# A change to a kernel

A Trainium2 kernel in raw Bass. Each change is traced through the code before it is run; then its result is given, and at the end why.

## The inputs

From the reference program:

~~~python
kernel_name = 'mk_perceiver_d1_seqx_r4_9c2898'
~~~

The reference program's inputs, by name, type and shape:

~~~text
x: float32 [16, 64, 1024]
ctx_4096: float32 [16, 1024, 1024]
L0_xattn_x1_scale: float32 [1]
L0_xattn_x1_zp: float32 [1]
L0_xattn_x2_scale: float32 [1]
L0_xattn_x2_zp: float32 [1]
L0_attn_Wqkv: float32 [1024, 1088]
L0_attn_Wo: float32 [1024, 1024]
L0_ffn_weight: float32 [1024, 1024]
L0_ffn_bias: float32 [1024]
L0_ffn_gate_w: float32 [8, 1024]
L0_ffn_in_channel_scale: float32 [8, 1024]
L0_ffn_out_channel_scale: float32 [8, 1024]
~~~

## The kernel

This version passes the check below. Parts that the changes do not touch are left out, as marked.

~~~python
from contextlib import ExitStack
import numpy as np
import concourse.bass as bass
from concourse import mybir
F32 = mybir.dt.float32
F16 = mybir.dt.float16
BF16 = mybir.dt.bfloat16
U8 = mybir.dt.uint8
FP8 = mybir.dt.float8e4
I16 = mybir.dt.int16
I32 = mybir.dt.int32
ALU = mybir.AluOpType
ACT = mybir.ActivationFunctionType
AX = mybir.AxisListType
P = 128
B, S, H = 16, 64, 1024
TILES = B * S // P
NH, D = 32, 32
NQKV = NH * D + 2 * D
KT = H // P
E = 8
HALF = 512
# ... lines 23 to 33 left out
def bias_factors():
    base = 2.0 ** (-2.0 ** (-(np.log2(NH) - 3)))
    slopes = (base ** np.arange(1, NH + 1, dtype=np.float64)).astype(np.float32)
    slopes = slopes.reshape(2, 2, 2, 2, 2).transpose(2, 0, 3, 1, 4).reshape(2, NH // 2)
    pos = np.arange(S, dtype=np.float32)
    d = pos[None, :] - pos[:, None]
    mask = np.where(d <= 0, np.float32(0), np.float32(NEG_INF)).astype(np.float32)
    return np.concatenate([np.repeat(slopes, S, axis=0), np.tile(d, (2, 1)), np.tile(mask, (2, 1))], axis=1)
class Step:
# ... lines 43 to 45 left out
    def is_step(self, *steps):
        return self.i in steps
# ... lines 48 to 67 left out
class Chain:
    def __init__(self, e, sem):
        self.e, self.sem, self.n = e, sem, 0
    def link(self, ins):
        ins.then_inc(self.sem, 1)
        self.n += 1
        self.e.wait_ge(self.sem, self.n)
# ... lines 75 to 86 left out
def build(nc, x, context, wqkv, wo, w_t, bias, quant_in, small_in, scales_in, out):
    ctx = ExitStack()
    with ctx:
        def sb(name, shape, dt):
            return ctx.enter_context(nc.sbuf_tensor(name, shape, dt))
        def sem(name):
            return ctx.enter_context(nc.semaphore(name))
        Wqkv = [sb(f"Wqkv_{p}", [P, KT, NQKV], F16) for p in ("hi", "lo")]
# ... lines 95 to 100 left out
        alibi_sb = sb("alibi_sb", [P, NH // 2 * S], F32)
        bias_sb = sb("bias_sb", [P, H], F32)
        small_sb = sb("small_sb", [P, 4 + KT * E + NH // 2 + 2 * S], F32)
        gate_sb = small_sb[:, 4:4 + KT * E].rearrange("p (k e) -> p k e", e=E)
        bias_parts = small_sb[:, 4 + KT * E:]
        slopes_sb, dist_sb, mask_sb = bias_parts[:, 0:NH // 2], bias_parts[:, NH // 2:NH // 2 + S], bias_parts[:, NH // 2 + S:]
        sign_sb, lower_sb, pair_sb = small_sb[0:4 * E, 0:1], small_sb[0:4 * E, 1:2], small_sb[:, 2:4]
# ... lines 108 to 110 left out
        ident_h = sb("ident_h", [P, P], F16)
        zfrac = sb("zfrac", [P, 3, S], BF16)
# ... lines 113 to 134 left out
        qT = [sb(f"qT_{p}", [P, 2, KT, S], F16) for p in ("hi", "lo")]
        kbd = [sb(f"kbd_{p}", [P, 2, 2 * S], F16) for p in ("hi", "lo")]
        vbd = [[sb(f"vbd{k}_{p}", [P, 2, 2 * D], F16) for p in ("hi", "lo")] for k in range(2)]
        Pr = sb("Pr", [P, 2, NH // 2 * S], F32)
        PT = [sb(f"PT_{p}", [P, 2, HALF], F16) for p in ("hi", "lo")]
# ... lines 140 to 151 left out
        C = ctx.enter_context(nc.psum_tensor("C", [P, 2, HALF], F32))
        T = ctx.enter_context(nc.psum_tensor("T", [P, 2, HALF], F32))
        R = ctx.enter_context(nc.psum_tensor("R", [P, 4, HALF], F32))
        s_quant = sem("s_quant")
        s_const = sem("s_const")
        s_alibi = sem("s_alibi")
# ... lines 158 to 167 left out
        s_whi = sem("s_whi")
# ... lines 169 to 212 left out
        s_is = sem("s_is")
        s_xs = sem("s_xs")
# ... lines 215 to 231 left out
        wt_v = w_t.rearrange("(k p) n -> p k n", p=P)
        def uses(t, c):
            return t * 2 + c // RING + (2 if t > 1 else 0)
        def weight_uses(kind):
            return uses(1, ITEMS - 1) + {"wo": 1, "ffn": 2}[kind]
        def weight_piece(k):
            return ring[:, k, :].rearrange("p (k n) -> p k n", k=2)
        def piece(t, h, b):
            return t * 4 + 2 * h + b
        def heads(h, b):
            return Pr[:, b, h * HALF:(h + 1) * HALF]
        def by_head(h, b):
            return heads(h, b).rearrange("p (g k) -> p g k", k=S)
        def of_heads(h, b):
            return mx[:, b, 8 * h:8 * h + 8]
        def to_heads(h, b):
            return of_heads(h, b).unsqueeze(2).broadcast_to([P, 8, S])
        def scores_to(t, h):
            return R[:, 2:4, :] if t < 2 and h == 1 else R[:, 0:2, :]
# ... lines 251 to 257 left out
        def project_to(m, n):
            return C[:, 1 - n, :] if m == 0 else R[:, n, :]
        def query_to(i, n):
            return C[:, 1 - n, :] if i == 1 else R[:, 2 + n, :]
        def ffn_to(t, n):
            return C[:, n, :] if t == TILES - 2 else R[:, 2 + n, :]
        last_sums = (R[:, 2, :], C[:, 0, 0:HALF // 2], C[:, 1, 0:HALF // 2])
        last_cols = (slice(0, HALF), slice(HALF, 3 * HALF // 2), slice(3 * HALF // 2, H))
        last_rows = (slice(0, 2), slice(2, 4), slice(4, KT))
        def last_scales(c):
            return R[:, 3, :] if c == 2 else T[:, Step(TILES).bank(f"is{c}"), 0:HALF // 2]
        block = ctx.enter_context(nc.Block())
        @block.sync
        def _(e):
            def load_piece(slot, use, dst, src):
                at_least(e, s_rf[slot], use)
                e.dma_start(dst, src).then_inc(s_ld[slot], 16)
            def load_context(t, first, count):
                for c in range(first, first + count):
                    pair, b = divmod(c, 2)
                    src = ctx_v[t * 2 + b:t * 2 + b + 1, :, 2 * pair:2 * pair + 2, :]
                    load_piece(c % RING, uses(t, c),
                               ring[:, c % RING, :].rearrange("p (k n) -> p k n", k=2),
                               src.rearrange("o p k n -> (o p) k n"))
            def turn_over(t):
                e.wait_ge(s_a, t + 1)
                at_least(e, s_ctx, t * 4)
                e.dma_start_transpose(out=aT[:, :, :], in_=a16[:, :]).then_inc(s_aT, 16)
            e.dma_start(quant[:, :], quant_in).then_inc(s_quant, 16)
            def loads(t):
                load_context(t, 0, 4)
                if t == 0:
                    e.dma_start(X[1][:, :], x_v[1]).then_inc(s_x[1], 16)
                load_context(t, 4, 2)
                if t == 1:
                    e.wait_ge(s_prep, 3)
                    e.dma_start(X[2][:, :], x_v[2]).then_inc(s_x[0], 16)
                if t == 3:
                    turn_over(t)
# ... lines 297 to 303 stand in the diff
            loads(0)
            for k in range(KT):
                e.dma_start(wqkv_raw[k], wqkv_v[:, k, :]).then_inc(s_lw[k], 16)
# ... lines 307 to 319 stand in the diff
            for t in range(3, TILES):
                loads(t)
            def store(t, cols):
                e.dma_start(out_v[t, :, cols], X[t % XBUFS][:, cols]).then_inc(s_out, 16)
            e.wait_ge(s_y, (TILES - 1) * 2)
            store(TILES - 2, slice(0, H))
            for n in range(2):
                e.wait_ge(s_y, (TILES - 1) * 2 + n + 1)
                store(TILES - 1, last_cols[n])
            e.wait_ge(s_end, 1)
            store(TILES - 1, last_cols[2])
            e.wait_ge(s_out, 16 * (TILES + 2))
        dq = 1.0 / (C_W * C_LN)
        @block.gpsimd
        def _(e):
            chain = Chain(e, s_pool)
            link = chain.link
            e.memset(rs[:, 3:4], 0.0).then_inc(s_warm, 1)
            e.memset(bfill[:, BRING * H // 2:], BASE_PAIR).then_inc(s_fill, 1)
            for m in (ident, ident_h):
                link(e.memset(m[:, :], 0.0))
                link(e.affine_select(out=m[:, :], in_=m[:, :], compare_op=ALU.not_equal,
                                     fill=1.0, base=0, pattern=[[-1, P]], channel_multiplier=1))
            for hi, lo in vbd:
                link(e.memset(hi[:, :, :], 0.0))
                link(e.memset(lo[:, :, :], 0.0))
            for k, value in enumerate((-0.5, EPS)):
                link(e.memset(consts[:, k:k + 1], value))
            e.nop().then_inc(s_init, 1)
            def inv_std(k, t):
                e.wait_ge(s_st[k], t + 1)
                link(e.tensor_tensor(rstd[k][:, 0:1], mv[k][:, 1:2], consts[:, 1:2], ALU.add))
                e.tensor_tensor(rstd[k][:, 1:2], rstd[k][:, 0:1], consts[:, 0:1], ALU.pow)\
                    .then_inc(s_rstd[k], 1)
            def with_row_sum(t):
                e.wait_ge(s_row, t + 1)
                x_t = X[t % XBUFS]
                e.tensor_tensor(x_t[:, :], x_t[:, :], rowsum[:, 1:2].broadcast_to([P, H]), ALU.add)\
                    .then_inc(s_xc, 1)
            def with_bias(m):
                if m == 0:
                    e.wait_ge(s_bias, 16)
                e.wait_ge(s_xl2, m + 1 + (m == TILES - 1))
                x_m = X[m % XBUFS]
                e.tensor_tensor(x_m[:, :], x_m[:, :], bias_sb[:, :], ALU.add).then_inc(s_x2b, 1)
            def total(t, n):
                cols, x_t = slice(n * HALF, (n + 1) * HALF), X[t % XBUFS]
                e.wait_ge(s_fe, t * 2 + n + 1)
                if n == 0:
                    e.wait_ge(s_x2b, t + 1)
                e.tensor_tensor(x_t[:, cols], x_t[:, cols], XL[:, cols], ALU.add).then_inc(s_y, 1)
# ... lines 371 to 384 stand in the diff
                inv_std(0, 1)
# ... lines 386 to 392 stand in the diff
                inv_std(0, 2)
                subtract_max(e, 0, 1, 0)
                subtract_max(e, 0, 1, 1)
                normalize(0, 0, 0)
                normalize(0, 0, 1)
# ... lines 398 to 404 stand in the diff
                normalize(1, 0, 1)
                subtract_max(e, 1, 1, 0)
                subtract_max(e, 1, 1, 1)
# ... lines 408 to 413 stand in the diff
                inv_std(1, 2)
                total(0, 0)
                total(0, 1)
            def opening(s):
                m = s.i - 1
                subtract_max(e, m, 1, 1)
                normalize(m, 1, 0)
                normalize(m, 1, 1)
                with_bias(s.i - 2)
                total(s.i - 2, 0)
                inv_std(1, s.i)
                if s.next:
                    inv_std(0, s.i + 1)
                total(s.i - 2, 1)
            def burst(s):
                if not s.is_step(2):
                    inv_std(2, s.i - 1)
                if s.next:
                    with_row_sum(s.i + 1)
# ... lines 433 to 435 left out
            def tail(s, last):
# ... lines 437 to 446 left out
                for n in range(2):
                    cols = last_cols[n]
                    e.wait_ge(s_fe, t * 2 + n + 1)
                    e.tensor_tensor(x_t[:, cols], x_t[:, cols], XL[:, cols], ALU.add).then_inc(s_y, 1)
            run_steps(entry, step_0, step_1, opening, burst, tail)
        @block.scalar
        def _(e):
            def hi_part(dst, src, scale, done):
                e.activation(dst, src, ACT.Identity, scale=scale).then_inc(done, 1)
            def load_x(t):
                if t < XBUFS:
                    e.wait_ge(s_prep, 3)
                else:
                    e.wait_ge(s_out, 16 * (t - XBUFS + 1))
                e.dma_start(X[t % XBUFS][:, :], x_v[t]).then_inc(s_x[t % 2], 16)
            def conv(t, c):
                slot, use = c % RING, uses(t, c)
                e.wait_ge(s_ld[slot], (use + 1) * 16)
                before = (t - 1) * 4 + 4 if c < 2 else (t - 1) * 4 + c // 2 + 1
                at_least(e, s_ctx, before if c < BRING else t * 4 + 1)
                e.activation(b8[:, c % BRING, :], ring[:, slot, :], ACT.Identity, scale=qR2,
                             bias=qZ2).then_inc(s_rf[slot], 1)
            def wqkv_hi(first, count):
                for k in range(first, first + count):
                    e.wait_ge(s_lw[k], 16)
                    e.activation(Wqkv[0][:, k, :], wqkv_raw[k], ACT.Identity, scale=C_W).then_inc(s_whi, 1)
            def wo_hi(k):
                e.wait_ge(s_ld[k], (weight_uses("wo") + 1) * 16)
                if k == 0:
                    e.wait_ge(s_wlo, KT)
                e.activation(Wo[0][:, 2 * k:2 * k + 2, :], weight_piece(k), ACT.Identity, scale=C_W)\
                    .then_inc(s_whi, 1)
            def sign(k):
                e.wait_ge(s_ld[k], (weight_uses("ffn") + 1) * 16)
                e.activation(sgn[:, 2 * k:2 * k + 2, :], weight_piece(k), ACT.Sign, scale=1.0,
                             saturate=False).then_inc(s_rf[k], 1)
            def exp(t, h, b):
                e.wait_ge(s_sub[b], t * 2 + h + 1)
                e.activation(heads(h, b), heads(h, b), ACT.Exp).then_inc(s_exp, 1)
            def outscale_copy(s):
# ... lines 487 to 491 left out
                e.activation(XL[:, :], R[:, 0:2, :].rearrange("p a n -> p (a n)"), ACT.Identity)\
# ... lines 493 to 503 left out
            def o_hi(s, h):
                m = s.i - 1
                e.wait_ge(s_pv, m * 4 + 2 * h + 2)
                at_least(e, s_wo, m * 2)
                e.activation(attT_half(0, h), T[:, s.bank(f"O{h}"), :]
                             .rearrange("p (b g t) -> p b g t", b=2, t=S),
                             ACT.Identity, scale=C_ATT).then_inc(s_ohi, 1)
# ... lines 511 to 516 left out
            def k_copy(s):
                e.wait_ge(s_kv, s.i + 1)
                at_least(e, s_Tk, s.i)
                e.activation(k_sb[:, :].rearrange("p (r d) -> p r d", r=4),
                             C[:, 0, 0:D].unsqueeze(1).broadcast_to([P, 4, D]), ACT.Identity,
                             scale=dq).then_inc(s_k, 1)
            def v_copy(s):
# ... lines 524 to 526 left out
                for b in range(2):
                    for h in range(2):
                        last = e.activation(hi[h * S:(h + 1) * S, b, h * D:(h + 1) * D],
                                            C[b * S:(b + 1) * S, 0, D:2 * D], ACT.Identity, scale=dq)
# ... lines 531 to 536 left out
            def q_hi(s, c):
                e.wait_ge(s_qT, s.i * 2 + c + 1)
                at_least(e, s_sc, s.i * 2)
                hi_part(qT[0][:, :, 4 * c:4 * c + 4, :].rearrange("p b g t -> p b (g t)"),
                        query_to(s.i, c).rearrange("p (b q) -> p b q", b=2), dq, s_qhi)
            def k_hi(s):
                e.wait_ge(s_Tk, s.i + 1)
                if s.is_step(0):
                    e.wait_ge(s_const, 16)
                at_least(e, s_sc, s.i * 2)
                for j in range(2):
                    last = e.activation(kbd[0][:, :, j * S:(j + 1) * S],
# ... lines 549 to 557 left out
            def router_exp(s):
                m = s.i - 1
                e.wait_ge(s_nmx, m + 1)
                e.activation(rt[:, E:2 * E], rl[:, 0:E], ACT.Exp, bias=rs[:, 0:1]).then_inc(s_rexp, 1)
            def rt_copy(s):
                m = s.i - 1
                e.wait_ge(s_rT, m + 1)
                at_least(e, s_os, m)
                hi_part(rT[:, :], T[0:4 * E, s.bank("rT"), :].bitcast(F16)[:, 0:P], 1.0,
                        s_free[s.bank("rT")])
            def xs_hi(s, c):
                m = s.i - 1
                e.wait_ge(s_xs, m * 2 + c + 1)
                if c == 0:
# ... lines 572 to 577 stand in the diff
            e.wait_ge(s_prep, 1)
            def entry():
                conv(0, 0)
                conv(0, 1)
                conv(0, 2)
                t0_copy(Step(-1))
                conv(0, 3)
                conv(0, 4)
                conv(0, 5)
            def step_0(s):
                conv(0, 6)
                wqkv_hi(0, 2)
                t0_copy(s)
                wqkv_hi(2, 2)
                t1_hi(s, 0)
                t1_hi(s, 1)
                wqkv_hi(4, 4)
                for c in range(3):
                    conv(1, c)
                k_copy(s)
                q_hi(s, 0)
                k_hi(s)
                q_hi(s, 1)
                v_copy(s)
                conv(1, 4)
# ... lines 603 to 647 stand in the diff
                t2_copy(s, 0)
                t2_copy(s, 1)
                conv(2, 5)
                router_exp(s)
                conv(2, 6)
                rt_copy(s)
                conv(2, 7)
                xs_hi(s, 0)
                xs_hi(s, 1)
                conv(3, 0)
                outscale_copy(ahead)
# ... lines 659 to 664 stand in the diff
                    load_x(s.i + 1)
                conv(s.i, 7)
                exp(m, 1, 0)
                pt_hi(s, 0, 0)
                pt_hi(s, 0, 1)
                exp(m, 1, 1)
                o_hi(s, 0)
                outscale_copy(s)
                if s.next:
                    conv(s.i + 1, 0)
                    conv(s.i + 1, 1)
                pt_hi(s, 1, 0)
                pt_hi(s, 1, 1)
                if s.next:
                    conv(s.i + 1, 2)
                o_hi(s, 1)
                t1_hi(s, 0)
                t1_hi(s, 1)
                if s.next:
                    conv(s.i + 1, 3)
                store(s)
            def burst(s):
                if s.next and not s.is_step(2):
                    conv(s.i + 1, 4)
                k_copy(s)
                v_copy(s)
# ... lines 691 to 715 stand in the diff
                t = TILES - 1
                exp(t, 1, 0)
                pt_hi(s, 0, 0)
                pt_hi(s, 0, 1)
                exp(t, 1, 1)
                outscale_copy(s)
                o_hi(s, 0)
                pt_hi(s, 1, 0)
                pt_hi(s, 1, 1)
                o_hi(s, 1)
                t2_copy(s, 0)
                t2_copy(s, 1)
                router_exp(s)
                rt_copy(s)
# ... lines 730 to 736 left out
        def _(e):
            chain = Chain(e, s_dve)
            link = chain.link
            def lo_part(dst, src, hi, scale, done):
                if scale == 1.0:
                    e.tensor_tensor(dst, src, hi, ALU.subtract).then_inc(done, 1)
                else:
                    e.scalar_tensor_tensor(dst, src, scale, hi, ALU.mult, ALU.subtract)\
# ... lines 745 to 747 left out
            link(e.reciprocal(qR2, qS2))
            link(e.tensor_scalar(qZ2s, qZ2, BASE, None, ALU.add))
            e.tensor_tensor(qS12, qS1, qS2, ALU.mult).then_inc(s_prep, 1)
            e.wait_ge(s_prep, 1)
            link(e.reciprocal(qR1, qS1))
            link(e.tensor_scalar(zi32[:, :], qZ1, 0.0, 255.0, ALU.max, ALU.min))
            link(e.tensor_copy(qZi, zi32[:, :]))
            link(e.tensor_tensor(qF, qZi, qZ1, ALU.subtract))
            link(e.tensor_scalar(zflag[:, :], qF, 0.0, None, ALU.not_equal))
            link(e.scalar_tensor_tensor(qC, qZ2s, -1.0, qS12, ALU.mult, ALU.mult))
            link(e.tensor_scalar(qKf, qF, float(H), None, ALU.mult))
            link(e.tensor_copy(zfrac[:, 0, :], qF.broadcast_to([P, S])))
            link(e.tensor_tensor(qT1, qF, zfrac[:, 0, 0:1], ALU.subtract))
            link(e.tensor_copy(zfrac[:, 1, :], qT1.broadcast_to([P, S])))
            link(e.tensor_tensor(qT2, qT1, zfrac[:, 1, 0:1], ALU.subtract))
            e.tensor_copy(zfrac[:, 2, :], qT2.broadcast_to([P, S])).then_inc(s_prep, 1)
            e.wait_ge(s_prep, 2)
            def wqkv_lo(first, count):
                for k in range(first, first + count):
                    e.wait_ge(s_whi, k + 1)
                    lo_part(Wqkv[1][:, k, :], wqkv_raw[k], Wqkv[0][:, k, :], C_W, s_wlo)
            def wo_lo(k):
# ... lines 770 to 775 stand in the diff
                    e.wait_ge(s_scales, 32)
                part, raw = scales[:, k, :], scales_raw[k]
                link(e.tensor_copy(part, raw))
                link(e.tensor_scalar(part, part, sign_sb, None, ALU.mult))
                last = e.scalar_tensor_tensor(part, raw, lower_sb, part, ALU.mult, ALU.add)
                if k == 0:
                    link(last)
                else:
                    last.then_inc(s_prep, 1)
            def conv(t, c):
                e.wait_ge(s_ld[c % RING], (uses(t, c) + 1) * 16)
                e.wait_ge(s_ctx, t * 4 + 1 if c >= BRING else (t - 1) * 4 + c // 2 + 1)
                e.tensor_scalar(b8[:, c % BRING, :], ring[:, c % RING, :], qR2, qZ2, ALU.mult, ALU.add)\
                    .then_inc(s_rf[c % RING], 1)
            def half_stats(k, src, h):
                link(e.bn_stats(st[k][:, h, :], src[:, h * HALF:(h + 1) * HALF]))
# ... lines 792 to 796 left out
            def norm(k, t, dst, src, ins_done):
                e.wait_ge(s_rstd[k], t + 1)
                ins = e.tensor_scalar(dst[:, :], src[:, :], mv[k][:, 0:1], rstd[k][:, 1:2],
                                      ALU.subtract, ALU.mult)
                ins_done(ins)
            def norm0_rows(t):
                at_least(e, s_T1, {0: 0, 1: 0, 2: 2}.get(t, 2 * t))
                e.wait_ge(s_rstd[0], t + 1)
                link(e.tensor_scalar(tok[:, :], x_in(t)[:, :], mv[0][:, 0:1], rstd[0][:, 1:2],
                                     ALU.subtract, ALU.mult))
                at_least(e, s_T0, min(t, 2))
                at_least(e, s_aT, 16 * (t - 2))
                link(e.tensor_scalar(aq, tok[:, :], qR1, qZ1, ALU.mult, ALU.add))
            def norm0_quant(t):
                link(e.tensor_scalar(aq, aq, 0.0, 255.0, ALU.max, ALU.min))
                at_least(e, s_xc, t)
                e.tensor_scalar(a16[:, :], aq, qZi, None, ALU.subtract, ALU.add,
                                accum_out=rowsum[:, 0:1]).then_inc(s_a, 1)
                e.wait_ge(s_a, t + 1)
                e.tensor_scalar(rowsum[:, 1:2], rowsum[:, 0:1], qKf, qC, ALU.add, ALU.mult)\
                    .then_inc(s_row, 1)
# ... lines 818 to 822 left out
            def x1(s):
# ... lines 824 to 826 left out
                e.scalar_tensor_tensor(src[:, :], C[:, :, :].rearrange("p a n -> p (a n)"), qS12,
                                       src[:, :], ALU.mult, ALU.add).then_inc(s_x1, 1)
# ... lines 829 to 839 left out
            def v_lo(s):
                e.wait_ge(s_vhi, s.i + 1)
                hi, lo = vbd[s.i % 2]
                for b in range(2):
                    for h in range(2):
                        at = (slice(h * S, (h + 1) * S), b, slice(h * D, (h + 1) * D))
                        last = e.scalar_tensor_tensor(lo[at], C[b * S:(b + 1) * S, 0, D:2 * D],
                                                      1.0 / (C_W * C_LN), hi[at],
                                                      ALU.mult, ALU.subtract)
# ... lines 849 to 853 left out
            def k_lo(s):
                bank = s.bank("Tk")
                e.wait_ge(s_khi, s.i + 1)
                for j in range(2):
                    at = (slice(None), slice(None), slice(j * S, (j + 1) * S))
                    last = e.scalar_tensor_tensor(kbd[1][at], T[:, bank, 0:P]
                                                  .rearrange("p (b k) -> p b k", b=2),
                                                  pair_sb[:, j:j + 1], kbd[0][at],
                                                  ALU.mult, ALU.subtract)
                last.then_inc(s_free[bank], 1)
            def scores_in(t, h, b):
                e.wait_ge(s_sc, t * 2 + h + 1)
                if piece(t, h, b) == 0:
                    e.wait_ge(s_alibi, 1)
                at_least(e, s_PT, piece(t - 1, h, b) + 1)
                rows, bias_rows = (r.rearrange("p (r c) -> p r c", r=2)
                                   for r in (heads(h, b), alibi_sb[:, h * HALF:(h + 1) * HALF]))
                e.scalar_tensor_tensor(rows, scores_to(t, h)[:, :, b * 256:(b + 1) * 256], SCALE, bias_rows,
                                       ALU.mult, ALU.add).then_inc(s_stt, 1)
# ... lines 873 to 875 left out
            def row_sum(t, h, b):
                e.wait_ge(s_exp, piece(t, h, b) + 1)
                link(e.tensor_reduce(of_heads(h, b), by_head(h, b), AX.X, ALU.add))
                e.reciprocal(of_heads(h, b), of_heads(h, b)).then_inc(s_rcp, 1)
# ... lines 880 to 883 left out
            def o_lo(s, h):
                bank = s.bank(f"O{h}")
                e.wait_ge(s_ohi, (s.i - 1) * 2 + h + 1)
                for b in range(2):
                    last = e.scalar_tensor_tensor(
                        attT_half(1, h)[:, b, :, :],
                        T[:, bank, b * 256:(b + 1) * 256].rearrange("p (g t) -> p g t", t=S),
                        C_ATT, attT_half(0, h)[:, b, :, :], ALU.mult, ALU.subtract)
                last.then_inc(s_free[bank], 1)
            def x2(s, n):
                m = s.i - 1
                x_m = X[m % XBUFS]
                e.wait_ge(s_wo, m * 2 + n + 1)
                cols = slice(n * HALF, (n + 1) * HALF)
                e.scalar_tensor_tensor(x_m[:, cols], project_to(m, n), 1.0 / (C_W * C_ATT), x_m[:, cols],
                                       ALU.mult, ALU.add).then_inc(s_x2, 1)
                e.wait_ge(s_x2, m * 2 + n + 1)
                if n == 0:
                    half_stats(2, x_m, 0)
                else:
                    stats(2, x_m, (1,))
            def last_norm2(m):
                e.wait_ge(s_T1, TILES * 2)
                e.wait_ge(s_rstd[2], m + 1)
                for n in range(2):
                    cols = slice(n * HALF, (n + 1) * HALF)
                    e.tensor_scalar(tok[:, cols], X[m % XBUFS][:, cols], mv[2][:, 0:1],
                                    rstd[2][:, 1:2], ALU.subtract, ALU.mult).then_inc(s_xl2, 1)
# ... lines 912 to 921 left out
            def router_probs(s):
                m = s.i - 1
                e.wait_ge(s_rexp, m + 1)
                link(e.tensor_reduce(rs[:, 1:2], rt[:, E:2 * E], AX.X, ALU.add))
                link(e.reciprocal(rs[:, 2:3], rs[:, 1:2]))
                link(e.tensor_scalar(rt[:, 2 * E:3 * E], rt[:, E:2 * E], rs[:, 2:3], None, ALU.mult))
                at_least(e, s_rT, m)
                r2 = rt[:, 2 * E:3 * E].unsqueeze(1).broadcast_to([P, 2, E])
                link(e.tensor_copy(rstack[:, 0:2, :], r2))
                e.tensor_tensor(rstack[:, 2:4, :], r2, rstack[:, 0:2, :], ALU.subtract)\
                    .then_inc(s_rst, 1)
            def xs(s, c):
# ... lines 934 to 936 left out
                e.scalar_tensor_tensor(rows, T[:, bank, :], C_XS, rows, ALU.mult, ALU.mult)\
# ... lines 938 to 942 left out
            def result(s, n):
                t = s.i - 2
                cols = slice(n * HALF, (n + 1) * HALF)
                e.wait_ge(s_ose, t + 1)
                e.wait_ge(s_ffn, t * 2 + n + 1)
                e.scalar_tensor_tensor(XL[:, cols], ffn_to(t, n), 1.0 / C_XS, XL[:, cols],
                                       ALU.mult, ALU.mult).then_inc(s_fe, 1)
            def last_xs(c):
                e.wait_ge(s_is, (TILES - 1) * 2 + c + 1)
                rows = ln2T[:, last_rows[c], :].rearrange("p k t -> p (k t)")
                e.scalar_tensor_tensor(rows, last_scales(c), C_XS, rows, ALU.mult, ALU.mult)                    .then_inc(s_xs, 1)
# ... lines 954 to 957 left out
            def last_result(n):
                cols = last_cols[n]
                e.wait_ge(s_ose, TILES)
                e.wait_ge(s_ffn, (TILES - 1) * 2 + n + 1)
                e.scalar_tensor_tensor(XL[:, cols], last_sums[n], 1.0 / C_XS, XL[:, cols],
                                       ALU.mult, ALU.mult).then_inc(s_fe, 1)
            def softmax_in(t, h):
                scores_in(t, h, 0)
                scores_in(t, h, 1)
                row_max(t, h, 0)
                if t > 1:
                    subtract_max(e, t, h, 0)
                row_max(t, h, 1)
            def entry():
# ... lines 972 to 977 stand in the diff
                scales_by_part(0)
                conv(0, 7)
                scales_by_part(1)
            def step_0(s):
                x1(s)
                norm1(s)
                wqkv_lo(0, 1)
                t1_lo(s, 0)
                t1_lo(s, 1)
                wqkv_lo(1, 7)
                conv(1, 3)
                q_lo(s, 0)
                k_lo(s)
                q_lo(s, 1)
                v_lo(s)
                softmax_in(0, 0)
            def step_1(s, ahead):
                stats0(2)
                softmax_in(0, 1)
                row_sum(0, 0, 0)
                row_sum(0, 0, 1)
                norm0_rows(2)
                x1(s)
                pt_lo(s, 0, 0)
# ... lines 1002 to 1016 stand in the diff
                q_lo(s, 0)
                wo_lo(3)
# ... lines 1019 to 1033 stand in the diff
                norm2(s)
                o_lo(ahead, 1)
                stats0(3)
                router_max(s)
                router_probs(s)
                xs(s, 0)
                xs(s, 1)
                xs_lo(s, 0)
                xs_lo(s, 1)
                x2(ahead, 0)
                x2(ahead, 1)
                x1(ahead)
                norm1(ahead)
                result(ahead, 0)
# ... lines 1048 to 1050 left out
            def opening(s):
                m = s.i - 1
                row_sum(m, 1, 0)
                pt_lo(s, 0, 0)
                pt_lo(s, 0, 1)
                row_sum(m, 1, 1)
# ... lines 1057 to 1068 left out
                x2(s, 0)
                x2(s, 1)
            def burst(s):
# ... lines 1072 to 1074 left out
                if s.next:
                    norm0_rows(s.i + 1)
                    norm0_quant(s.i + 1)
# ... lines 1078 to 1090 left out
                row_sum(s.i, 0, 0)
                row_sum(s.i, 0, 1)
                softmax_in(s.i, 1)
            def tail(s, last):
                t = TILES - 1
                row_sum(t, 1, 0)
                pt_lo(s, 0, 0)
                pt_lo(s, 0, 1)
                row_sum(t, 1, 1)
# ... lines 1100 to 1104 left out
                x2(s, 0)
                x2(s, 1)
# ... lines 1107 to 1121 left out
                e.tensor_tensor(x_t[:, cols], x_t[:, cols], XL[:, cols], ALU.add).then_inc(s_end, 1)
            run_steps(entry, step_0, step_1, opening, burst, tail)
        @block.tensor
        def _(e):
            e.wait_ge(s_init, 1)
            e.wait_ge(s_prep, 2)
            uneven = e.alloc_register("uneven")
            e.reg_load(uneven, zflag[0:1, 0:1])
            low, high = range(KT // 2), range(KT // 2, KT)
            def k_low(ks):
                return ks[0] == 0
            def bank_for(s, name):
                bank = s.bank(name)
                at_least(e, s_free[bank], s.turn(name))
                return bank
            def emptied(s, name):
                e.wait_ge(s_free[s.bank(name)], s.turn(name) + 1)
            def split_product(dst, lhs, rhs, first, last):
# ... lines 1140 to 1148 stand in the diff
                for k in range(KT):
                    at = slice(k * P, (k + 1) * P)
                    last = e.transpose(T[:, bank, :].bitcast(F16)[:, at], a16[:, at], ident_h[:, :])
                last.then_inc(s_T0, 1)
            def context(t, pair):
                if pair == 0:
                    if t < 2:
                        emptied(Step(t - 1), "T0")
                    else:
                        e.wait_ge(s_aT, 16 * (t - 1))
                    if t == 2:
                        e.wait_ge(s_x2, 2)
                    at_least(e, s_k, t)
                    at_least(e, s_v, t)
# ... lines 1163 to 1166 left out
                def products(k, lhs, first, last):
                    for n in range(2):
                        for b in range(2):
                            ins = e.matmul(C[b * S:(b + 1) * S, n, :], lhs(b),
                                           b16[:, (2 * pair + b) % BRING, k, n * HALF:(n + 1) * HALF],
                                           start=first, stop=last)
                    return ins
                def rows(k):
                    return lambda b: aT[:, 2 * pair + k, b * S:(b + 1) * S]
# ... lines 1176 to 1190 left out
            def kv(s, ks=range(KT)):
# ... lines 1192 to 1195 left out
                for k in ks:
                    if s.is_step(0):
                        e.wait_ge(s_wlo, k + 1)
                    last = split_product(C[:, 0, 0:2 * D], [t[:, k, :] for t in T16],
                                         [w[:, k, H:NQKV] for w in Wqkv], k == 0, k == KT - 1)
                if ks[-1] == KT - 1:
                    last.then_inc(s_kv, 1)
            def query(s, n, ks=range(KT)):
                if k_low(ks):
                    if s.is_step(1) and n == 1:
# ... lines 1206 to 1209 left out
                for k in ks:
                    rows = [t[:, k, :].rearrange("p (b t) -> p b t", b=2) for t in T16]
                    for g in range(4):
                        dst = query_to(s.i, n).rearrange("p (b g t) -> p g b t", b=2, t=S)[:, g]
                        at = (4 * n + g) * P
                        hi, lo = (w[:, k, at:at + P] for w in Wqkv)
# ... lines 1216 to 1258 left out
            def project(s, n, ks):
# ... lines 1260 to 1270 left out
                for k in ks:
                    if m == 0 and n == 0:
                        e.wait_ge(s_rf[k // 2], weight_uses("wo") + 1)
                    last = split_product(project_to(m, n), [t[:, k, :] for t in attT],
                                         [w[:, k, n * HALF:(n + 1) * HALF] for w in Wo],
# ... lines 1276 to 1298 left out
            def router_t(s):
                bank = bank_for(s, "rT")
                e.wait_ge(s_rst, s.i)
                e.transpose(T[0:4 * E, bank, :].bitcast(F16)[:, 0:P],
                            rstack[:, :, :].rearrange("p a e -> p (a e)"), ident_h[:, :])\
                    .then_inc(s_rT, 1)
            def inscale(s, c):
                bank = bank_for(s, f"is{c}")
                if c == 0:
                    emptied(s, "rT")
                    if s.is_step(1):
# ... lines 1310 to 1315 left out
            def outscale(s, n):
                if s.i <= TILES:
                    emptied(Step(s.i - 1), f"is{n}")
                if s.is_step(2):
# ... lines 1320 to 1324 left out
                ins = e.matmul(R[:, n, :], rT[:, :], outsc[:, n * HALF:(n + 1) * HALF],
# ... lines 1326 to 1328 left out
            def ffn(s, n, ks):
                if s.is_step(2) and n == 0 and k_low(ks):
# ... lines 1331 to 1335 left out
                for k in ks:
                    for part in range(2):
                        last = e.matmul(ffn_to(s.i - 2, n), XS[part][:, k, :],
                                        sgn[:, k, n * HALF:(n + 1) * HALF],
# ... lines 1340 to 1356 left out
                    e.wait_ge(s_fe, (TILES - 2) * 2 + n)
                for c in chunks:
                    e.wait_ge(s_xslo, c + 1)
                    for k in range(last_rows[c].start, last_rows[c].stop):
                        for part in range(2):
                            last = e.matmul(last_sums[n], XS[part][:, k, :], sgn[:, k, cols],
                                            start=k == 0 and part == 0, stop=k == KT - 1 and part == 1)
                if k == KT - 1:
                    last.then_inc(s_ffn, 1)
            def entry():
                t0(Step(-1))
                context(0, 0)
                context(0, 1)
            def step_0(s):
# ... lines 1371 to 1379 stand in the diff
                    if k < KT - 2:
                        query(s, 1, [k])
                tk(s)
                query(s, 1, range(KT - 2, KT))
                scores(s, 0)
                scores(s, 1)
                context(1, 0)
                context(1, 1)
            def step_1(s, ahead):
                context(1, 2)
# ... lines 1390 to 1398 stand in the diff
                query(s, 0, low[2:])
                tk(s)
                query(s, 0, high[:2])
                pt(s, 1, 0)
                pt(s, 1, 1)
                query(s, 0, high[2:])
                query(s, 1, low)
                pv(s, 1)
                scores(s, 0)
                query(s, 1, high)
                project(s, 0, low)
                scores(s, 1)
                project(s, 1, low)
                pt(ahead, 0, 0)
# ... lines 1413 to 1432 left out
                ffn(ahead, 0, low)
                outscale(ahead, 0)
                outscale(ahead, 1)
                ffn(ahead, 0, high)
                ffn(ahead, 1, low)
                t1(ahead)
                ffn(ahead, 1, high)
            def opening(s):
                context(s.i, 2)
                ffn(s, 0, low)
                pt(s, 0, 0)
                pt(s, 0, 1)
                ffn(s, 0, high)
# ... lines 1446 to 1449 left out
                ffn(s, 1, low)
# ... lines 1451 to 1455 left out
                ffn(s, 1, high)
# ... lines 1457 to 1459 left out
            def burst(s):
# ... lines 1461 to 1479 left out
                else:
                    ffn(Step(TILES), 0, low[:2])
                scores(s, 1)
            def tail(s, last):
                ffn(s, 0, low[2:])
                pt(s, 0, 0)
                ffn(s, 0, high[:1])
                pt(s, 0, 1)
                ffn(s, 0, high[1:])
                outscale(s, 0)
                outscale(s, 1)
                ffn(s, 1, low[:1])
                pv(s, 0)
                ffn(s, 1, low[1:])
                project(s, 0, low)
                pt(s, 1, 0)
                pt(s, 1, 1)
                project(s, 1, low)
                pv(s, 1)
                ffn(s, 1, high[:2])
# ... lines 1500 to 1516 stand in the diff
                    last_ffn(n, [1, 2])
            run_steps(entry, step_0, step_1, opening, burst, tail)
_INS = ["x", "ctx_4096", "L0_attn_Wqkv", "L0_attn_Wo", "L0_ffn_weight", "L0_ffn_bias"]
_SCALARS = ["L0_xattn_x1_scale", "L0_xattn_x1_zp", "L0_xattn_x2_scale", "L0_xattn_x2_zp"]
def small_table(gate_w):
    t = np.zeros((P, 4), np.float32)
    rows = np.arange(P)
    lower = rows[:4 * E] // E % 2
    t[:4 * E, 0] = 1 - 2 * lower
    t[:4 * E, 1] = lower
    t[:, 2] = rows // D % 2 == 0
    t[:, 3] = rows // D % 2 == 1
    gate = gate_w.T.reshape(KT, P, E).transpose(1, 0, 2).reshape(P, KT * E)
    return np.concatenate([t, gate, bias_factors()], axis=1).astype(np.float32)
def kernel(**inputs):
# ... lines 1532 to 1537 left out
    arrays["small_in"] = small_table(np.asarray(inputs["L0_ffn_gate_w"]))
# ... lines 1539 to 1544 left out
    out = nc.dram_tensor("out", (B, S, H), F32, kind="ExternalOutput").ap()
# ... lines 1546 to 1548 left out
~~~

## The check

Each version is built for the chip and then run in the instruction-level simulator with its race detector on. The run must end, and the outputs must be finite and agree with the reference within bounds. A version can fail by a data race, a semaphore race, a deadlock, NaN or inf, wrong values, a read of memory that it has not written, or a refusal by the build. The simulator fills memory that was never written with NaN and refuses most reads of bytes that still belong to an earlier tile.

## Change 1, to the kernel above

~~~diff
--- before.py
+++ after.py
@@ -297,7 +297,6 @@
                 if t == 0:
                     for k in range(2):
                         e.dma_start(scales_raw[k], scales_in[:, k, :]).then_inc(s_scales, 16)
-                    e.dma_start(small_sb[:, :], small_in).then_inc(s_const, 16)
                 load_context(t, 6, 2)
                 if t > 3:
                     turn_over(t)
@@ -307,13 +306,10 @@
             loads(1)
             for k in range(KT // 2):
                 load_piece(k, weight_uses("wo"), weight_piece(k), wo_v[:, 2 * k:2 * k + 2, :])
+            for k in range(KT // 2):
+                load_piece(k, weight_uses("ffn"), weight_piece(k), wt_v[:, 2 * k:2 * k + 2, :])
+            load_context(2, 0, 2)
             turn_over(2)
-            def load_signs(first, count):
-                for k in range(first, first + count):
-                    load_piece(k, weight_uses("ffn"), weight_piece(k), wt_v[:, 2 * k:2 * k + 2, :])
-            load_signs(0, 3)
-            load_context(2, 0, 2)
-            load_signs(3, 1)
             e.dma_start(bias_sb[:, :], bias.rearrange("(o n) -> o n", o=1).broadcast_to([P, H]))\
                 .then_inc(s_bias, 16)
             load_context(2, 2, ITEMS - 2)
@@ -371,14 +367,6 @@
             def normalize(t, h, b):
                 e.wait_ge(s_rcp, piece(t, h, b) + 1)
                 e.tensor_tensor(by_head(h, b), by_head(h, b), to_heads(h, b), ALU.mult).then_inc(s_nrm, 1)
-            def attention_bias():
-                e.wait_ge(s_const, 16)
-                table = alibi_sb[:, :].rearrange("p (g k) -> p g k", k=S)
-                heads_by_keys = [P, NH // 2, S]
-                link(e.tensor_tensor(table, slopes_sb.unsqueeze(2).broadcast_to(heads_by_keys),
-                                     dist_sb.unsqueeze(1).broadcast_to(heads_by_keys), ALU.mult))
-                e.tensor_tensor(table, table, mask_sb.unsqueeze(1).broadcast_to(heads_by_keys), ALU.add)\
-                    .then_inc(s_alibi, 1)
             def entry():
                 inv_std(0, 0)
                 with_row_sum(0)
@@ -386,7 +374,6 @@
                 with_row_sum(1)
             def step_0(s):
                 inv_std(1, 0)
-                attention_bias()
                 subtract_max(e, 0, 0, 0)
                 subtract_max(e, 0, 0, 1)
             def step_1(s, ahead):
@@ -398,7 +385,6 @@
                 inv_std(1, 1)
                 normalize(0, 1, 0)
                 normalize(0, 1, 1)
-                with_row_sum(2)
                 subtract_max(e, 1, 0, 0)
                 subtract_max(e, 1, 0, 1)
                 normalize(1, 0, 0)
@@ -408,6 +394,7 @@
                 normalize(1, 1, 0)
                 normalize(1, 1, 1)
                 inv_std(2, 0)
+                with_row_sum(2)
                 with_bias(0)
                 inv_std(0, 3)
                 inv_std(2, 1)
@@ -572,6 +559,7 @@
                     at_least(e, s_ffn, m * 2)
                 hi_part(XS[0][:, 4 * c:4 * c + 4, :], ln2T[:, 4 * c:4 * c + 4, :], 1.0, s_xshi)
             e.dma_start(X[0][:, :], x_v[0]).then_inc(s_x[0], 16)
+            e.dma_start(small_sb[:, :], small_in).then_inc(s_const, 16)
             e.wait_ge(s_warm, 1)
             e.wait_ge(s_fill, 2)
             e.activation(rs[:, 2:3], rs[:, 3:4], ACT.Identity)
@@ -603,45 +591,45 @@
                 conv(1, 5)
             def step_1(s, ahead):
                 exp(0, 0, 0)
+                conv(1, 6)
                 exp(0, 0, 1)
-                conv(1, 6)
+                conv(1, 7)
                 exp(0, 1, 0)
-                conv(1, 7)
-                exp(0, 1, 1)
                 pt_hi(s, 0, 0)
                 pt_hi(s, 0, 1)
+                exp(0, 1, 1)
                 wo_hi(0)
                 t1_hi(s, 0)
                 t1_hi(s, 1)
                 wo_hi(1)
                 k_copy(s)
                 v_copy(s)
+                o_hi(s, 0)
                 wo_hi(2)
-                o_hi(s, 0)
                 k_hi(s)
                 wo_hi(3)
                 pt_hi(s, 1, 0)
                 pt_hi(s, 1, 1)
-                load_x(3)
                 sign(0)
                 q_hi(s, 0)
+                o_hi(s, 1)
                 sign(1)
-                o_hi(s, 1)
+                q_hi(s, 1)
+                load_x(3)
                 sign(2)
-                q_hi(s, 1)
                 exp(1, 0, 0)
                 exp(1, 0, 1)
                 sign(3)
-                conv(2, 0)
                 pt_hi(ahead, 0, 0)
                 pt_hi(ahead, 0, 1)
+                conv(2, 0)
                 exp(1, 1, 0)
                 exp(1, 1, 1)
+                o_hi(ahead, 0)
                 conv(2, 1)
-                o_hi(ahead, 0)
-                conv(2, 2)
                 pt_hi(ahead, 1, 0)
                 pt_hi(ahead, 1, 1)
+                conv(2, 2)
                 conv(2, 3)
                 o_hi(ahead, 1)
                 conv(2, 4)
@@ -659,6 +647,7 @@
                 conv(3, 1)
                 t1_hi(ahead, 0)
                 t1_hi(ahead, 1)
+                conv(3, 2)
             def opening(s):
                 m = s.i - 1
                 if s.next:
@@ -691,25 +680,23 @@
                 k_hi(s)
                 if s.is_step(2):
                     store(s)
-                    conv(s.i + 1, 2)
+                    conv(s.i + 1, 3)
                 elif s.next:
                     conv(s.i + 1, 5)
                 t2_copy(s, 0)
                 t2_copy(s, 1)
                 q_hi(s, 0)
                 if s.is_step(2):
-                    conv(s.i + 1, 3)
+                    conv(s.i + 1, 4)
                 router_exp(s)
+                rt_copy(s)
                 if s.is_step(2):
-                    conv(s.i + 1, 4)
-                rt_copy(s)
+                    conv(s.i + 1, 5)
                 exp(s.i, 0, 0)
                 xs_hi(s, 0)
                 xs_hi(s, 1)
                 q_hi(s, 1)
                 exp(s.i, 0, 1)
-                if s.is_step(2):
-                    conv(s.i + 1, 5)
                 if s.next:
                     conv(s.i + 1, 6)
             def tail(s, last):
@@ -770,6 +757,14 @@
                 e.wait_ge(s_whi, KT + k + 1)
                 hi, lo = (w[:, 2 * k:2 * k + 2, :] for w in Wo)
                 lo_part(lo, weight_piece(k), hi, C_W, s_rf[k])
+            def attention_bias():
+                e.wait_ge(s_const, 16)
+                table = alibi_sb[:, :].rearrange("p (g k) -> p g k", k=S)
+                heads_by_keys = [P, NH // 2, S]
+                link(e.tensor_tensor(table, slopes_sb.unsqueeze(2).broadcast_to(heads_by_keys),
+                                     dist_sb.unsqueeze(1).broadcast_to(heads_by_keys), ALU.mult))
+                e.tensor_tensor(table, table, mask_sb.unsqueeze(1).broadcast_to(heads_by_keys), ALU.add)\
+                    .then_inc(s_alibi, 1)
             def scales_by_part(k):
                 if k == 0:
                     e.wait_ge(s_const, 16)
@@ -972,6 +967,7 @@
                 stats0(0)
                 norm0_rows(0)
                 norm0_quant(0)
+                attention_bias()
                 stats0(1)
                 norm0_rows(1)
                 norm0_quant(1)
@@ -1002,15 +998,14 @@
                 norm1(s)
                 pt_lo(s, 0, 1)
                 row_sum(0, 1, 0)
-                row_sum(0, 1, 1)
                 t1_lo(s, 0)
                 t1_lo(s, 1)
-                norm0_quant(2)
+                row_sum(0, 1, 1)
                 wo_lo(0)
                 v_lo(s)
-                wo_lo(1)
                 o_lo(s, 0)
                 k_lo(s)
+                wo_lo(1)
                 wo_lo(2)
                 pt_lo(s, 1, 0)
                 pt_lo(s, 1, 1)
@@ -1019,15 +1014,16 @@
                 softmax_in(1, 0)
                 o_lo(s, 1)
                 q_lo(s, 1)
+                norm0_quant(2)
                 row_sum(1, 0, 0)
                 row_sum(1, 0, 1)
                 softmax_in(1, 1)
                 pt_lo(ahead, 0, 0)
                 pt_lo(ahead, 0, 1)
-                x2(s, 0)
                 row_sum(1, 1, 0)
                 row_sum(1, 1, 1)
                 o_lo(ahead, 0)
+                x2(s, 0)
                 x2(s, 1)
                 pt_lo(ahead, 1, 0)
                 pt_lo(ahead, 1, 1)
@@ -1140,9 +1136,9 @@
                 e.matmul(dst, lhs[0], rhs[0], start=first, stop=False)
                 e.matmul(dst, lhs[0], rhs[1], start=False, stop=False)
                 return e.matmul(dst, lhs[1], rhs[0], start=False, stop=last)
-            def keep_clock(count):
+            def keep_clock(count, bank=3):
                 for _ in range(count):
-                    e.matmul(R[:, 3, 0:P], ident_h[:, :], ident_h[:, :], start=True, stop=True)
+                    e.matmul(R[:, bank, :], ident_h[:, :], Wqkv[0][:, 0, 0:HALF], start=True, stop=True)
             def t0(s):
                 bank = bank_for(s, "T0")
                 e.wait_ge(s_a, s.i + 2)
@@ -1371,9 +1367,10 @@
                 context(0, 2)
                 t0(s)
                 context(0, 3)
-                keep_clock(40)
+                e.wait_ge(s_whi, 1)
+                keep_clock(9)
                 t1(s)
-                keep_clock(24)
+                keep_clock(4)
                 for k in range(KT):
                     kv(s, [k])
                     query(s, 0, [k])
@@ -1390,9 +1387,9 @@
                 context(1, 3)
                 pt(s, 0, 0)
                 pt(s, 0, 1)
-                keep_clock(24)
+                keep_clock(6)
                 t1(s)
-                keep_clock(14)
+                keep_clock(4)
                 kv(s)
                 query(s, 0, low[:2])
                 pv(s, 0)
@@ -1500,17 +1497,18 @@
                 project(s, 0, high)
                 project(s, 1, high)
                 ffn(s, 1, high[2:3])
-                keep_clock(56)
+                keep_clock(15)
                 t2(s)
                 router(s)
                 ffn(s, 1, high[3:])
-                keep_clock(22)
+                keep_clock(6)
                 router_t(s)
-                keep_clock(6)
+                keep_clock(2)
                 for c in range(3):
                     last_inscale(s, c)
                 outscale(last, 0)
                 outscale(last, 1)
+                keep_clock(3, bank=2)
                 for n in range(3):
                     last_ffn(n, [0])
                 for n in range(3):
~~~

### Trace

1. The hunks, in order.
- Sync `loads`: the `small_sb` load leaves this queue.
- Sync after `loads(1)`: the four "ffn" pieces, then `load_context(2, 0, 2)`, now precede `turn_over(2)`. This touches ring slots, `s_rf`, `s_ld`, `s_a` and `s_aT`.
- GpSimd: `attention_bias` is removed, and `with_row_sum(2)` moves behind `inv_std(2, 0)` (`s_row`, `s_xc`, `X[2]`).
- Scalar: the `small_sb` load follows the X[0] load. `step_1` is reordered, `conv(3, 2)` is appended, and the step-2 burst convs shift.
- Vector: `attention_bias` is added in `entry`. In `step_1`, `row_sum(0,1,1)`, `norm0_quant(2)`, `wo_lo(1)` and `x2(s,0)` move.
- Tensor: `keep_clock` writes a whole bank of R, reads `Wqkv[0]`, and has new counts. There is one new wait on `s_whi` and one call on bank 2.

2. `small_sb`. Its only visible writer is the scalar-queue DMA, with `then_inc(s_const, 16)`. `attention_bias` begins with `e.wait_ge(s_const, 16)`, `scales_by_part(0)` waits the same, and `k_hi` waits the same at step 0. The DMA is issued before the scalar engine's first wait, so Vector cannot block it. The full 16 is awaited, which the Trainium skill (DMA: Bandwidth & Descriptors) names as the point where all data has landed.

3. `attention_bias` on Vector. Operands are `slopes_sb` and `dist_sb` broadcast to [128, 16, 64], in SBUF from partition 0, fp32. Both inputs start in one quadrant. The multiply goes through `link`, which waits on `s_dve`, before the add reads `table`. The reader `scores_in` waits `s_alibi` at piece 0, and the increment is earlier on the same queue. No stall arises.

4. Ring counts. With two uses per slot per tile and eight items, RING is 4. So `uses(1,7)`=3, "wo" is use 4, "ffn" is use 5 and `uses(2,0)`=6. Loading ffn piece k needs `s_rf[k]` at 5, given by `wo_lo(k)`. `load_context(2,0,2)` needs `s_rf[0]` and `s_rf[1]` at 6, given by `sign(0)` and `sign(1)`. Slot 2 needs 6 from `sign(2)`, after `turn_over(2)`.

5. Can `turn_over(2)` close a cycle? It waits `s_a` at 3, from `norm0_quant(2)`, now behind `q_lo(s,1)`. That follows `wo_lo(3)`, `softmax_in(1,0)` and `o_lo(s,1)`. Tensor supplies them through `pv(s,1)`, `scores(s,0)` and `query(s,1,high)`, all before any tile-2 context. Scalar supplies them through `o_hi(s,1)`, `sign(1)` and `q_hi(s,1)`. `sign(1)` needs only ffn load 1, issued before `turn_over(2)`. `sign(2)` and `sign(3)` also have their loads ahead of it. `conv(2,0)` and `conv(2,1)` are loaded before it, and `conv(2,2)` needs it, but every Scalar operation feeding `norm0_quant(2)` stands earlier. The chain is acyclic.

6. Scalar against Vector at the start of `step_1`. Scalar now does `pt_hi(s,0,0)` and `pt_hi(s,0,1)` before `exp(0,1,1)`. These need `normalize(0,0,b)`, hence `row_sum(0,0,b)`, hence exps 1 and 2, already issued. Vector asks for piece 3 only at `row_sum(0,1,1)`, after both `pt_lo` and `t1_lo`. Nothing before it needs `exp(0,1,1)`. The `s_exp` order remains pieces 0, 1, 2, 3, so counts keep their meaning. `conv(1,6)` and `conv(1,7)` need slots consumed by `conv(1,2)` and Vector's `conv(1,3)` in `step_0`.

7. `o_hi(s,0)` before `wo_hi(2)`, `o_lo(s,0)` before `wo_lo(1)`. `pv(s,0)` is issued after `kv(s)` and two query pieces. `kv(s)` uses the t1 parts, which Vector and Scalar finish earlier. `wo_lo(1)` waits `s_whi` at 10, from `wo_hi(1)`, which is earlier on Scalar. This order is satisfiable.

8. Does delaying `x2(s,0)` strand Tensor? `context(2,0)` waits `s_x2` at 2, which always needed `x2(s,1)`, itself already behind `o_lo(ahead,0)`. `o_hi(ahead,0)` waits `s_wo` at 2, so both projections of tile 0 are finished by then. Lines 1260-1270 and 1413-1432 are left out; no printed wait asks for `s_x2` at 1 sooner.

9. `with_row_sum(2)`. It waits `s_row` at 3, so `norm0_quant(2)` is complete. The operations before it on GpSimd need pieces of tile 1 and the stats of `x2(s,1)`, none of which wait `s_xc` at 3. The next `rowsum` writer is `norm0_quant(3)`, with `at_least(e, s_xc, t)` at 3, so the read is protected.

10. `aq` must survive longer, from `norm0_rows(2)` to behind `q_lo(s,1)`. Its declaration is left out. `norm1(s)`, which already ran between the two halves, did not destroy it. The new interval includes Wo, vbd, kbd, attT, PT, qT and Pr writes, and no printed line shows any of them sharing bytes with `aq`. This stays an open risk, not a finding.

11. `load_x(3)` is later. The former position, long before tile 0 is stored, shows that XBUFS exceeds 3, so it waits only `s_prep` at 3. Its reader `stats0(3)` follows `norm2(s)`, and Scalar reaches the load without needing `stats0(3)`.

12. Convs of tile 3. The list is now 0, 1, 2 in `step_1`, then 3, 4, 5, 6 in the burst and 7 in the opening of step 3: each once. `conv(3,2)` waits `s_ctx` at 10, while `conv(3,0)` already waited 12. Its load needs `s_rf[2]` at 8, from `conv(2,6)`, earlier on Scalar. `turn_over(3)` is behind the loads of items 0 to 5, so `conv(3,5)` before `exp(2,0,0)` does not need it.

13. `keep_clock` operands: fp16 stationary [128,128], fp16 moving [128,512], fp32 output of one bank. The Trainium skill (PSUM — Partial Sum Buffer) allows 512 fp32 columns per matmul. In `step_0`, `e.wait_ge(s_whi, 1)` follows `wqkv_hi`'s first write, which needs only `conv(0,6)` and its load; `conv(0,6)` needs at most the first context. `ident_h` is covered by `s_init`.

14. Wider bank-3 writes in `step_1`. `scores_to(0,1)` is `R[:, 2:4, :]`, and `scores_in(0,1,1)` reads columns 256 to 511 of bank 3, newly overwritten. Is that read over? `pt(s,0,0)` consumes `normalize(0,0,0)`, which waits `s_rcp` at 1. `row_sum(0,0,0)` comes after the whole `softmax_in(0,1)` on Vector. The read is ordered ahead of the matmuls.

15. Tail. Tile 6 uses C for ffn, and the last R[2], R[3] users are the tile-7 queries, whose hi and lo copies must finish before `scores`. `last_inscale(2)` writes R bank 3 after the bank-3 calls. The bank-2 call precedes `last_ffn(0, [0])`, whose first matmul has `start` true, so filler sums are discarded. `outscale` uses banks 0 and 1.

16. No fault is established. The riskiest new access is the full-bank filler over the bank that held `scores(0,1)`, closed by `e.wait_ge(s_rcp, piece(t, h, b) + 1)` in `normalize` behind `softmax_in(0, 1)`. The remaining doubts are hidden aliasing of `aq` and hidden Tensor waits. The forecast is a pass.

Verdict before the run: it passes the check (chance of passing: 82 in 100).

### Result

The version passed the check. It also gave the right result on a Trainium2 chip.

## Why change 1 passed

A near version failed with a data race:

~~~text
PsumBankConflict: PSUM bank conflict (core 0): DVE READ(R) and the earlier PE WRITE(R) both use PSUM bank 7, partitions 0-31, and nothing orders them: the earlier instruction is PE instruction #3841 and engine DVE is only synchronized with PE instructions through #3836.
Prior Instruction I-7812 :  PE Matmult out=[dt.float32@R_set+1536:[[2048, 128], [1, 512]]] in=[dt.float16@Wqkv_hi_set:[[8704, 128], [1, 512]], dt.float16@ident_h_set:[[128, 128], [1, 128]]] start_tensor_calc=True stop_tensor_calc=True tile_size=(128, 128) tile_position=(0, 0) 
[cut]
~~~

From that version to this one:

~~~diff
--- before.py
+++ after.py
@@ -1137,7 +1137,7 @@
                 e.matmul(dst, lhs[0], rhs[1], start=False, stop=False)
                 return e.matmul(dst, lhs[1], rhs[0], start=False, stop=last)
-            def keep_clock(count):
+            def keep_clock(count, bank=3):
                 for _ in range(count):
-                    e.matmul(R[:, 3, :], ident_h[:, :], Wqkv[0][:, 0, 0:HALF], start=True, stop=True)
+                    e.matmul(R[:, bank, :], ident_h[:, :], Wqkv[0][:, 0, 0:HALF], start=True, stop=True)
             def t0(s):
                 bank = bank_for(s, "T0")
@@ -1509,5 +1509,5 @@
                 outscale(last, 0)
                 outscale(last, 1)
-                keep_clock(3)
+                keep_clock(3, bank=2)
                 for n in range(3):
                     last_ffn(n, [0])
~~~

In the tail, R bank 3 stops being scratch once the last scales are there. `last_scales(2)` is `R[:, 3, :]`: `last_inscale` for c = 2 fills it, and Vector's `last_xs(2)` reads it after `s_is`. That wait orders the read after the scales, not after any later Tensor write.

The near version issued `keep_clock(3)` on bank 3 after the last inscales and outscales. Its message gives a Matmult to `R_set+1536` (3 × 512, R's bank 3) reading `Wqkv_hi` and `ident_h`. It also gives a DVE read of R in PSUM bank 7, with DVE synchronized only through #3836 against #3841. The reader is likely `last_xs(2)`. The message gives the rule: two engines on one bank and quadrant need an order. The PSUM page agrees.

`keep_clock(3, bank=2)` keeps it right. Bank 2 is `last_sums[0]`, whose earlier tile-7 query readers finished before the scores could use qT, and its first `last_ffn` matmul has `start=k == 0 and part == 0`, so the filler sums are overwritten. The default `bank=3` calls in the tail come before `last_inscale`. Had a bank-3 filler landed before that read, it would also have replaced the scales; no run shown gives such values.

The trace in hindsight. The forecast was right. Step 15 came nearest: it placed the bank-3 calls before `last_inscale(2)` and the bank-2 call before `last_ffn(0, [0])`, but never named Vector's read of `last_scales(2)`, the access the near version raced with. Step 16 ranked the `step_1` filler as riskiest instead.

Step 6 is false in "Nothing before it needs `exp(0,1,1)`": `t1_lo` stands before `row_sum(0,1,1)` and, taking `t1_hi`'s output, likely needs it; on Scalar `t1_hi` is queued behind `exp(0,1,1)`. No cycle follows, since that exp waits for `subtract_max(e, 0, 1, 1)` and the two `pt_hi` ahead of it on Scalar need `row_sum(0,0,b)`; neither needs `t1_lo` or anything behind it on Vector.

Step 8 rested partly on left-out Tensor waits and step 10 on undeclared storage of `aq`; the pass settles both for the simulator.

To carry over. When a dummy matmul is added or moved to keep the clock up, list what its PSUM bank holds at that point and which engine has yet to read it. Use a bank whose old readers are finished and whose next matmul starts afresh.
